# A change to a kernel

A Trainium2 kernel in raw Bass. Each change is traced through the code before it is run; then its result is given, and at the end why.

## The inputs

From the reference program:

~~~python
kernel_name = 'mk_sandwich_d1_jaxref_r8_31ab17'
~~~

The reference program's inputs, by name, type and shape:

~~~text
L0_attn_x: float32 [8, 256, 256]
L0_attn_w_qkv: float32 [3072, 256]
L0_attn_w_o: float32 [256, 2048]
L0_attn_qn_g: float32 [128]
L0_attn_qn_b: float32 [128]
L0_attn_kn_g: float32 [128]
L0_attn_kn_b: float32 [128]
L0_ffn_gate_w: float32 [8, 256]
L0_ffn_w_gate: float32 [8, 256, 176]
L0_ffn_w_up: float32 [8, 256, 176]
L0_ffn_w_down: float32 [8, 176, 256]
L0_ffn_shgate_w: float32 [256]
L0_ffn_shw_gate: float32 [256, 352]
L0_ffn_shw_up: float32 [256, 352]
L0_ffn_shw_down: float32 [352, 256]
~~~

## The kernel

This version passes the check below. Parts that the changes do not touch are left out, as marked.

~~~python
from contextlib import ExitStack
import concourse.bass as bass
from concourse import mybir
ALU = mybir.AluOpType
ACT = mybir.ActivationFunctionType
AXX = mybir.AxisListType.X
F32 = mybir.dt.float32
F32R = mybir.dt.float32r
NB = 8
S = 256
HID = 256
H = 16
# ... lines 13 to 20 left out
NT = NB * S // 128
# ... lines 22 to 60 left out
NPAIR = NT // 2
PAIR = {U1 + 3 + p: p for p in range(NPAIR)}
SEND = U1 + 3 + NPAIR + 4
PPE = 5
PSUM = U1 + NT - UFIRST + 1
WOVEN = 129
def item(q):
    return ITEM.get(q, ("", 0))
# ... lines 69 to 84 left out
def program(nc, x_d, wqkv_d, wo_d, gb_d, sw_d, ew_d, cs_d, const_d, route_d, spare_d, out_d):
    with ExitStack() as ctx:
# ... lines 87 to 98 left out
        X = sb("X", [128, NT, HID])
# ... lines 100 to 135 left out
        pT = pb("pT", 512)
# ... lines 137 to 141 left out
        wo_raw = [X[:, 4 + 2 * (i % 6):6 + 2 * (i % 6), :] for i in range(H // 2)]
# ... lines 143 to 195 left out
        yl = [part(stage, 0, 1024), part(stage, 1024, 1024), part(ropes, 0, 1024), part(ropes, 1024, 1024),
              part(ropes, 2048, 1024), part(ropes, 3648, 1024), part(stage, 2048, 1024), part(stage, 3072, 1024)]
        yl = [y.rearrange("p (t c) -> p t c", t=2) for y in yl]
# ... lines 199 to 206 left out
        mv2 = sb("mv2", [128, 4, 2, 2])
        lr2 = sb("lr2", [128, 4, 2])
        nb2 = sb("nb2", [128, 4, 2])
# ... lines 210 to 225 left out
        pair_row = [y[:, :, 0:HID] for y in yl[:PPE]]
        pair_row += [pSum[p][:, :].rearrange("p (t c) -> p t c", t=2) for p in range(NPAIR - PPE)]
# ... lines 228 to 251 left out
        s_shared, s_y, s_fapp = (sem(n) for n in ("s_shared", "s_y", "s_fapp"))
# ... lines 253 to 258 left out
        s_bn2, s_aggr2, s_h2, s_hUlo, s_fsum, s_fres = (
            sem(n) for n in ("s_bn2", "s_aggr2", "s_h2", "s_hUlo", "s_fsum", "s_fres"))
# ... lines 261 to 267 left out
        s_var, s_lr, s_ovar, s_olr, s_var2, s_lr2, s_nb2, s_qvar, s_rs = (
            sem(n) for n in ("s_var", "s_lr", "s_ovar", "s_olr", "s_var2", "s_lr2", "s_nb2", "s_qvar", "s_rs"))
# ... lines 270 to 280 left out
        def root_of(p):
            return p // 2 if p < 6 else p - 3
        def wait_place(e, x):
            if x < 3:
                e.wait_ge(s_qkv, 4 * NG)
            elif x < 7:
# ... lines 287 to 296 left out
        def _(e):
            e.dma_start(X[:, 0:2, :], x_d[:, 0:2, :]).then_inc(s_dx[0], 16)
# ... lines 299 to 305 left out
            e.dma_start(X[:, 2:4, :], x_d[:, 2:4, :]).then_inc(s_dx[1], 16)
            e.dma_start(X[:, 4:16, :], wo_d[:, 0:12 * HID].rearrange("p (h c) -> p h c", c=HID)).then_inc(s_dwo[0], 16)
            e.wait_ge(s_wo, 2)
            e.dma_start(X[:, 4:8, :], wo_d[:, 12 * HID:].rearrange("p (h c) -> p h c", c=HID)).then_inc(s_dwo[1], 16)
            e.wait_ge(s_wo, H // 2)
            for y in range(2, NB // 2 + 1):
                e.dma_start(X[:, 4 * y - 4:4 * y, :], x_d[:, 4 * y - 4:4 * y, :]).then_inc(s_dx[y], 16)
# ... lines 313 to 353 left out
            for p in range(NPAIR):
                if p == 6:
                    e.wait_ge(s_hU, NT)
                e.dma_start(yl[p], ys_d[4 * 128 * p:4 * 128 * (p + 1), :].rearrange(
                    "(t p k) c -> p t (k c)", t=2, k=2)).then_inc(s_dyl[p], 16)
            for p in range(NPAIR - 1):
                e.wait_ge(s_fres, p + 1)
                e.dma_start(out_d[:, 2 * p:2 * p + 2, :], X[:, 2 * p:2 * p + 2, :]).then_inc(s_out, 16)
            for m in (NT - 2, NT - 1):
                e.wait_ge(s_fres, m - NT + NPAIR + 2)
                e.dma_start(out_d[:, m:m + 1, :], X[:, m:m + 1, :]).then_inc(s_out, 16)
            e.wait_ge(s_out, 16 * (NPAIR + 1))
        @block.tensor
        def _(e):
# ... lines 368 to 372 left out
            def ln1_T(b):
# ... lines 374 to 376 left out
                elif b == 1:
# ... lines 378 to 385 left out
            def places(c):
# ... lines 387 to 392 left out
                elif c == 2:
# ... lines 394 to 406 left out
            def qkv(u, y):
# ... lines 408 to 418 left out
                for kk in range(2):
                    if b == 0 and t == 0 and g == 0 and kk == 0:
                        e.wait_ge(s_wqlo_p, 1)
                    elif b == 0 and t == 0:
# ... lines 423 to 474 left out
            def out_proj(n):
# ... lines 476 to 480 left out
                elif h == 0:
# ... lines 482 to 514 left out
            def u_rows(m):
                if m == 0:
                    e.wait_ge(s_logit, NB - 1)
                elif m == 1:
                    e.wait_ge(s_t2, 2 * NU)
                    e.wait_ge(s_v, NU)
                elif m == UFIRST:
                    e.wait_ge(s_uact, UFIRST)
                elif m == UFIRST + 1:
# ... lines 524 to 530 left out
            def u_gate(m):
# ... lines 532 to 534 left out
                elif m == UFIRST:
# ... lines 536 to 543 left out
            def u_up(m):
# ... lines 545 to 547 left out
                elif m != UFIRST:
# ... lines 549 to 618 left out
            def r_down(j):
# ... lines 620 to 622 left out
                elif j == 1:
# ... lines 624 to 629 left out
            def pair_results(p):
                e.wait_ge(s_dyl[p], 16)
                if p == PPE:
                    e.wait_ge(s_y, NRT)
                elif p == PPE + 1:
# ... lines 635 to 637 left out
                e.matmul(pair_row[p], ident, yl[p][:, :, 0:HID], start=True, stop=False, skip_group_check=True)
                e.matmul(pair_row[p], ident, yl[p][:, :, HID:2 * HID], start=False, stop=False, skip_group_check=True)
            def pair_shared(p):
                e.wait_ge(s_shared, 2 * p + 2)
                e.matmul(pair_row[p], ident, shpair[p].rearrange("p (t c) -> p t c", t=2), start=False, stop=True,
                         skip_group_check=True).then_inc(s_psum, 1)
            def ffn(q):
# ... lines 645 to 653 left out
                elif kind == "U":
# ... lines 655 to 657 left out
                if q == PSUM:
                    pair_results(PPE)
# ... lines 660 to 677 left out
                if q == PSUM:
                    pair_shared(PPE)
                    for p in range(PPE + 1, NPAIR):
# ... lines 681 to 815 left out
        def _(e):
# ... lines 817 to 825 left out
            def spread(t, which):
# ... lines 827 to 829 left out
                elif which == "B":
# ... lines 831 to 861 left out
            def soft_exp(n):
                z = n % 4
                e.wait_ge(s_max, n + 1)
                for t in range(2):
                    a = e.activation(P[:, z, span(t)], P[:, z, span(t)], ACT.Exp, bias=nmx[:, z, t:t + 1], scale=-1.0,
# ... lines 867 to 900 left out
            def ln2_apply(b):
                e.wait_ge(s_nb2, b + 1)
                if b == NB - 1:
                    e.wait_ge(s_slots, 1)
                for t in range(2):
                    a = e.activation(rows[:, 2 * b + t, 0:HID], X[:, 2 * b + t, :], ACT.Identity,
                                     bias=nb2[:, b % 4, t:t + 1], scale=lr2[:, b % 4, t:t + 1])
                a.then_inc(s_h2row, 2)
            def ln2_hi(b):
                e.wait_ge(s_ln2T, b + 1)
                e.wait_ge(s_qkv, min(16 * (b + 2), 4 * NG))
                e.activation(hT[:, (b + 1) % 2, 0, :, :], pB[b].rearrange("p (k c) -> p k c", k=2),
                             ACT.Copy).then_inc(s_h2hi, 1)
            def logit_lo(b):
                e.wait_ge(s_logits, b + 1)
                e.activation(L[:, 2 * b:2 * b + 2, :], pL[b][:, :, NR:2 * NR], ACT.Copy).then_inc(s_lglo, 1)
            def u_rows_hi(m):
                e.wait_ge(s_hU, m + 1)
                if m >= 4:
                    e.wait_ge(s_ugate, m - 3)
                    e.wait_ge(s_uup, m - 3)
                else:
                    e.wait_ge(s_score, NHEAD)
                e.activation(h2T[m][:, 0, :, :], pX2[m].rearrange("p (k c) -> p k c", k=2),
                             ACT.Copy).then_inc(s_hUhi, 1)
            def choice(c):
                a, b = CHUNKS[c]
                e.wait_ge(s_gap, c + 1)
                e.activation(rows[:, a:b, WDIFF:WDIFF + 1].rearrange("p t c -> p (t c)"), gap[c], ACT.Tanh,
                             scale=0.5).then_inc(s_wdiff, 1)
            def shared_gate(a, b):
                e.wait_ge(s_logit, b // 2)
                e.activation(sgate[:, a:b], L[:, a:b, NE:NE + 1].rearrange("p t c -> p (t c)"), ACT.Tanh,
                             scale=0.5).then_inc(s_sgate, 1)
            def u_silu(m):
                e.wait_ge(s_ugate, m + 1)
                if m == UFIRST:
                    e.wait_ge(s_ract, NRT)
                if m >= 2:
                    e.wait_ge(s_uact, m - 1)
                e.activation(sgb[m % 2], pG, ACT.Silu).then_inc(s_usilu, 1)
            def u_hi(m):
                e.wait_ge(s_uT, m + 1)
                if m >= 2:
                    e.wait_ge(s_udown, m - 1)
                e.activation(aTs[m % 2][:, 0, :], pAT, ACT.Copy).then_inc(s_uhi, 1)
            def u_out(m):
                e.wait_ge(s_udown, m + 1)
                if m == 0:
                    e.wait_ge(s_qkT, 2 * NU)
                    e.wait_ge(s_shalf, 1)
                elif m == 14:
                    e.wait_ge(s_shalf, 2)
                e.activation(sh[m], pD, ACT.Copy, scale=sgate[:, m:m + 1]).then_inc(s_shared, 1)
            def x_hi(j):
                e.wait_ge(s_xT, j + 1)
                if j >= 2:
                    e.wait_ge(s_rup, j - 1)
                else:
                    e.wait_ge(s_uup, 1)
                e.activation(xT[j % 2][:, 0, :, :], pX.rearrange("p (k c) -> p k c", k=2),
                             ACT.Copy).then_inc(s_xhi, 1)
            def r_silu(j):
                e.wait_ge(s_rup, j + 1)
                if j >= 2:
                    e.wait_ge(s_ract, j - 1)
                else:
                    e.wait_ge(s_uact, UFIRST)
                e.activation(sgb[j % 2][:, 0:HE], pR[j % 2][:, 0:HE], ACT.Silu).then_inc(s_rsilu, 1)
            def r_hi(j):
                e.wait_ge(s_rT, j + 1)
                if j >= 2:
                    e.wait_ge(s_rdown, j - 1)
                e.activation(aTr[j % 2][:, 0, :], pRT, ACT.Copy).then_inc(s_rhi, 1)
            def r_out(j):
                e.wait_ge(s_rdown, j + 1)
                e.wait_ge(s_wsel, j // 4 + 1)
                if j >= YRING:
                    e.wait_ge(*ys_done(j - YRING))
                e.activation(yb[j % YRING], pY[j % 2], ACT.Copy, scale=wsel[:, j % 16:j % 16 + 1]).then_inc(s_y, 1)
            def last_apply(p):
                e.wait_ge(s_nb2, NB + root_of(p) + 1)
                for t in range(2):
# ... lines 984 to 989 stand in the diff
                before2, g = item(q - 2)
                after, k = item(q + 1)
                before3, f3 = item(q - 3)
                if q == U1 - 1:
                    u_rows_hi(UFIRST)
                if q == U1:
                    r_out(f3)
                    r_hi(h)
                    u_silu(i)
                    r_out(g)
                    u_rows_hi(i + 1)
                    r_out(h)
                elif kind == "U":
                    u_silu(i)
                if kind == "U" and after == "U" and q != U1:
                    u_rows_hi(i + 1)
                if before2 == "U" and q > U1:
                    u_out(g)
                if before == "U" and q > U1:
                    u_hi(h)
                if after == "R":
                    x_hi(k)
                if kind == "R":
                    if before3 == "R":
                        r_out(f3)
                    r_silu(i)
                    if before == "R":
                        r_hi(h)
                p = PAIR.get(q - 1, 0)
                if 0 < p < 6 and p % 2 == 1:
                    last_apply(p - 1)
# ... lines 1021 to 1026 stand in the diff
            e.activation(gb[:, 2:4, :], gb[:, 2:4, :], ACT.Copy, scale=float(D) ** -0.5).then_inc(s_gain, 1)
            wq_hi(0, 1)
            wq_mean(1, 0)
            spread(0, "A")
            spread(0, "C")
            for s in range(WOVEN):
                n = s - LS
                tu, tr = divmod(s - 5, 2)
                if QFIRST <= s <= 2 * NU:
                    rope((s - 1) // 2, (s - 1) % 2)
                if is_head(s, 5) and n % 2 == 0:
                    pv_hi((n - 5) // 2)
                if is_head(s, 4):
                    probs_hi(n - 4)
                if s % 16 == 13 and s // 16 + 1 < NB:
                    ln1_hi(s // 16 + 1)
                fb, fs = divmod(s - LATE - 15, 16)
                if 0 <= fb < NB - 2 and fs == 12:
                    ln2_hi(fb)
                if 0 <= fb < NB - 2 and fs == 14:
                    logit_lo(fb)
                if 0 < s < QFIRST:
                    rope((s - 1) // 2, (s - 1) % 2)
                if 0 <= tu < NU:
                    qT_hi(tu, tr)
                if is_head(s, 1):
                    soft_exp(n - 1)
                if is_head(s, 2):
                    soft_norm(n - 2)
                if 0 <= fb < NB and fs == 0:
                    attn_out(fb)
                if 0 <= fb < NB - 2 and fs == 10:
                    ln2_apply(fb)
                if s == 2:
                    wq_mean(1, 1)
                    spread(1, "A")
                    spread(1, "C")
                if s == 3:
                    spread(0, "B")
                    wq_hi(1, 0)
                if s == 4:
                    wq_hi(1, 1)
                    spread(1, "B")
                for g in (2, 3):
                    for kk in range(2):
                        if s == MEAN[g, kk]:
                            wq_mean(g, kk)
                        if s == HI[g, kk]:
                            wq_hi(g, kk)
                if s in WOS:
                    wo_hi(WOS.index(s))
                if s in SWHI:
                    sw_hi(SWHI.index(s))
                if s == COUNT0 + 1:
                    choice(0)
            probs_hi(117)
            sw_hi(2)
            soft_exp(120)
            qT_hi(62, 0)
            soft_norm(119)
            probs_hi(118)
            pv_hi(58)
            soft_norm(120)
            soft_exp(121)
            soft_norm(121)
            probs_hi(119)
            ew_hi(0)
            qT_hi(62, 1)
            soft_exp(122)
            probs_hi(120)
            ln2_apply(6)
            qT_hi(63, 0)
            pv_hi(59)
            ln2_hi(6)
            soft_exp(123)
            qT_hi(63, 1)
            probs_hi(121)
            ew_hi(1)
            soft_exp(124)
            logit_lo(6)
# ... lines 1107 to 1189 left out
        def _(e):
            def ln1_stats(b):
                e.wait_ge(s_dx[b if b < 2 else b // 2 + 1], 16)
                for t in range(2):
                    a = e.bn_stats(st[:, t, :], X[:, 2 * b + t, :])
# ... lines 1195 to 1199 left out
            def ln1_apply(b):
# ... lines 1201 to 1203 left out
                for t in range(2):
                    a = e.tensor_scalar(hrow[:, t, :], X[:, 2 * b + t, :], mv[:, t, 0:1], lr[:, t:t + 1], ALU.subtract,
                                        ALU.mult)
                a.then_inc(s_hrow, 1)
            def ln1_lo(b):
                e.wait_ge(s_hThi, b + 1)
                e.tensor_tensor(hT[:, b % 2, 1, :, :], pA[:, :].rearrange("p (k c) -> p k c", k=2),
                                f(hT[:, b % 2, 0, :, :]), ALU.subtract).then_inc(s_hT, 1)
            def wq_mean0(kk):
                m = wmean[:, 0, 5 * kk:5 * kk + 5]
                e.wait_ge(s_dwq[kk], 16)
                e.tensor_reduce(m, raw_q[0][:, kk, 0:QKW].rearrange("p (h d) -> p h d", h=5), AXX,
                                ALU.add).then_inc(s_wsum, 1)
                e.wait_ge(s_wsum, kk + 1)
                e.tensor_scalar(m, m, 1.0 / D, None, ALU.mult).then_inc(s_wmean_d, 1)
            def wq_centre(g, kk):
# ... lines 1220 to 1224 left out
                e.tensor_tensor(qk, qk, wmean[:, g, 5 * kk:5 * kk + 5].unsqueeze(2).to_broadcast([128, 5, D]),
                                ALU.subtract).then_inc(s_wcen, 1)
            def wq_lo(g, kk):
                e.wait_ge(s_wqhi, 2 * g + kk + 1)
                e.tensor_tensor(WQ[:, g, 1, kk, :], raw_q[g][:, kk, :], f(WQ[:, g, 0, kk, :]),
                                ALU.subtract).then_inc(s_wqlo_d, 1)
            def put(dst, tab, vec, swapped):
                for z in range(2 if swapped else 1):
                    w = D // 2 if swapped else D
                    v = gb[:, vec:vec + 3:2, w * (1 - z) if swapped else 0:][:, :, 0:w]
                    a = e.tensor_tensor(dst[:, 0:2, w * z:w * z + w],
                                        tab[:, w * z:w * z + w].unsqueeze(1).to_broadcast([128, 2, w]), v, ALU.mult)
# ... lines 1237 to 1244 left out
            def rope_end(u):
# ... lines 1246 to 1248 left out
                e.tensor_tensor(t1[:, z3, :], t1[:, z3, :], t2[:, z, :], ALU.add).then_inc(s_rope_d, 1)
                e.wait_ge(s_rope_d, 1)
                e.wait_ge(s_rs, u + 1)
                e.tensor_tensor(v3, v3, rs[:, z, :].unsqueeze(2).to_broadcast([128, 5, D]),
                                ALU.mult).then_inc(s_rope_d, 1)
# ... lines 1254 to 1256 left out
                e.tensor_tensor(v3, v3, TB[:, u % 2, :, :], ALU.add).then_inc(s_rope, 1)
            def place_read(c):
# ... lines 1259 to 1262 left out
                e.tensor_tensor(place[c], pPos[c], ebase.unsqueeze(1).to_broadcast([128, b - a, NE]),
                                ALU.add).then_inc(s_placed, 1)
            def rope(u, y):
# ... lines 1266 to 1273 left out
                e.tensor_tensor(t1[:, z3, h0 * D:h1 * D], pQ[:, h0 * D:h1 * D],
                                TA[:, t, h0:h1, :].rearrange("p h d -> p (h d)"), ALU.mult)
# ... lines 1276 to 1278 left out
                e.tensor_tensor(dst, src[:, :, ::-1, :], tab, ALU.mult).then_inc(s_t2, 1)
                if y == 1:
                    e.tensor_tensor(vh[:, G % 4, t, 1, :], pQ[:, QKW:GW], f(vh[:, G % 4, t, 0, :]),
                                    ALU.subtract).then_inc(s_v, 1)
            def qT_lo(u, r):
# ... lines 1284 to 1287 left out
                e.tensor_tensor(dst[1], pT[:, 0:n * 128].rearrange("p (h c) -> p h c", h=n), f(dst[0]),
                                ALU.subtract).then_inc(s_qT, 1)
            def soft_max(n):
# ... lines 1291 to 1293 left out
                e.tensor_tensor(P[:, z, span(0)], ps[:, 128:256], mask[:, 128:256], ALU.add).then_inc(s_masked, 1)
                e.tensor_tensor_reduce(P[:, z, span(1)], ps[:, 256:512], mask[:, 0:256], -1.0, 3e38, ALU.add, ALU.min,
                                       nmx[:, z, 1:2])
                e.wait_ge(s_masked, n + 1)
                e.tensor_tensor_reduce(P[:, z, span(0)], ps[:, 0:128], P[:, z, span(0)], -1.0, 3e38, ALU.add, ALU.min,
# ... lines 1299 to 1303 left out
            def probs_lo(n):
                e.wait_ge(s_PThi, n + 1)
                e.tensor_tensor(PT[:, 1, n % 2, :], pP[:, 0:384], f(PT[:, 0, n % 2, :]),
                                ALU.subtract).then_inc(s_PT, 1)
            def pv_lo(i):
                e.wait_ge(s_aThi, i + 1)
                e.tensor_tensor(aT[:, 1, :], pA[:, :], f(aT[:, 0, :]), ALU.subtract).then_inc(s_aT, 1)
            def wo_lo(i):
                e.wait_ge(s_wohi, i + 1)
                e.tensor_tensor(WO[:, 1, 2 * i:2 * i + 2, :], wo_raw[i], f(WO[:, 0, 2 * i:2 * i + 2, :]),
                                ALU.subtract).then_inc(s_wo, 1)
# ... lines 1315 to 1323 left out
            def out_scale(b):
                e.wait_ge(s_olr, b + 1)
                for t in range(2):
                    a = e.tensor_scalar(osb[:, t, :], osb[:, t, :], mv[:, 2 + t, 0:1], lr[:, 2 + t:3 + t], ALU.subtract,
                                        ALU.mult)
                a.then_inc(s_oscale, 1)
            def out_add(b):
                e.wait_ge(s_oscale, b + 1)
                e.tensor_tensor(X[:, 2 * b:2 * b + 2, :], X[:, 2 * b:2 * b + 2, :], osb[:, :, :], ALU.add).then_inc(s_res, 1)
            def router_constants():
                e.wait_ge(s_droute, 16)
                e.tensor_scalar(one[:, :], uptri_raw[:, 0:2], 0.0, 1.0, ALU.mult, ALU.add).then_inc(s_ones, 1)
# ... lines 1336 to 1339 left out
                e.tensor_tensor(rw[:, :, 1, :], rw_raw, f(rw[:, :, 0, :]), ALU.subtract).then_inc(s_ones, 1)
            def ew_lo(x):
                e.wait_ge(s_ewhi, x + 1)
                e.tensor_tensor(ew[x][:, ELO:EW], ew_raw[x % 3][:, 0:EB], f(ew[x][:, 0:EB]),
                                ALU.subtract).then_inc(s_ewlo, 1)
            def ew_half(x):
                b = slice(EB, EH)
                e.wait_ge(s_ewhi, x + 1)
                e.tensor_tensor(ew[x][64:128, b], ew_raw[x % 3][64:128, b], f(ew[x][64:128, b]),
                                ALU.subtract).then_inc(s_ewhalf, 1)
            def shared_half(k, a, b):
                e.wait_ge(s_sgate, k + 1)
                e.tensor_scalar(sgate[:, a:b], sgate[:, a:b], 0.5, 0.5, ALU.mult, ALU.add).then_inc(s_shalf, 1)
# ... lines 1353 to 1356 left out
            def norm_aggr(k):
# ... lines 1358 to 1360 left out
                elif k >= 4:
                    e.wait_ge(s_nb2, NB + root_of(k - NB - 4) + 1)
                for t in range(2):
                    a = e.bn_aggr(mv2[:, k % 4, t, :], st2[:, t, :])
                a.then_inc(s_aggr2, 1)
            def ln2_stats(b):
                e.wait_ge(s_res, b + 1)
                if b >= 1:
                    e.wait_ge(s_aggr2, b)
                for t in range(2):
                    a = e.bn_stats(st2[:, t, :], X[:, 2 * b + t, :])
                a.then_inc(s_bn2, 1)
                norm_aggr(b)
            def ln2_lo(b):
                e.wait_ge(s_h2hi, b + 1)
                e.tensor_tensor(hT[:, (b + 1) % 2, 1, :, :], pB[b].rearrange("p (k c) -> p k c", k=2),
                                f(hT[:, (b + 1) % 2, 0, :, :]), ALU.subtract).then_inc(s_h2, 1)
            def logit(b):
                e.wait_ge(s_lglo, b + 1)
                e.tensor_tensor(L[:, 2 * b:2 * b + 2, :], pL[b][:, :, 0:NR], L[:, 2 * b:2 * b + 2, :],
                                ALU.add).then_inc(s_logit, 1)
            def u_rows_lo(m):
                e.wait_ge(s_hUhi, m + 1)
                e.tensor_tensor(h2T[m][:, 1, :, :], pX2[m].rearrange("p (k c) -> p k c", k=2),
                                f(h2T[m][:, 0, :, :]), ALU.subtract).then_inc(s_hUlo, 1)
            def u_act(m):
# ... lines 1387 to 1390 left out
                e.tensor_tensor(actb[m % 2][:, 0:NSH], sgb[m % 2], pU, ALU.mult).then_inc(s_uact, 1)
            def u_lo(m):
                e.wait_ge(s_uhi, m + 1)
                e.tensor_tensor(aTs[m % 2][:, 1, :], pAT, f(aTs[m % 2][:, 0, :]), ALU.subtract).then_inc(s_ulo, 1)
# ... lines 1395 to 1411 left out
            def route_first(c, y):
# ... lines 1413 to 1415 left out
                e.scalar_tensor_tensor(val[c], val[c], -64.0, iota.unsqueeze(1).to_broadcast([128, b - a, NE]), ALU.mult,
                                       ALU.add).then_inc(s_route, 1)
# ... lines 1418 to 1423 left out
            def route_next(c):
                a, b = CHUNKS[c]
                e.wait_ge(s_chain, 5 * c + 1)
                e.scalar_tensor_tensor(lw[c], oh12[c][:, 0, :, :], -3e38, L[:, a:b, 0:NE], ALU.mult,
                                       ALU.add).then_inc(s_route, 1)
            def route_gap(c):
                a, b = CHUNKS[c]
                e.tensor_tensor(gap[c], m12[c][:, 0, :], m12[c][:, 1, :], ALU.subtract).then_inc(s_gap, 1)
                e.wait_ge(s_chain, 5 * c + 2)
                e.tensor_tensor(oh[:, a:b, :], oh12[c][:, 0, :, :], oh12[c][:, 1, :, :], ALU.add).then_inc(s_oh, 1)
            def route_count(c):
                a, b = CHUNKS[c]
                e.wait_ge(s_oh, c + 1)
                e.tensor_reduce(fresh[c], f(oh[:, a:b, :]).rearrange("p t e -> p e t"), AXX,
                                ALU.add).then_inc(s_chain, 1)
# ... lines 1439 to 1441 left out
                else:
                    e.tensor_tensor(csum[:, c, :], f(csum[:, c - 1, :]), fresh[c], ALU.add).then_inc(s_csum, 1)
# ... lines 1444 to 1448 left out
                route_next(c)
                route_max(c, 1)
                route_first(c, 1)
                route_hot(c, 1)
            def ends(c, col):
                a, b = CHUNKS[c]
                return rows[:, a:b, col:col + 1].rearrange("p t c -> p (t c)")
            def place_own(c):
                a, b = CHUNKS[c]
                e.wait_ge(s_placed, c + 1)
                e.tensor_tensor(prod[c], oh12[c], place[c].unsqueeze(1).to_broadcast([128, 2, b - a, NE]),
                                ALU.mult).then_inc(s_chain, 1)
                e.wait_ge(s_chain, 5 * c + 4)
                e.tensor_reduce(s12[c], prod[c], AXX, ALU.add).then_inc(s_chain, 1)
            def place_ends(c):
                a, b = CHUNKS[c]
                e.wait_ge(s_wdiff, c + 1)
                e.tensor_scalar(ends(c, WSEC), ends(c, WDIFF), -0.5, 0.5, ALU.mult, ALU.add)
                e.wait_ge(s_chain, 5 * c + 5)
                e.tensor_copy(ends(c, SLOT1), s12[c][:, 0, :])
                e.tensor_copy(slots[:, :, a:b], s12[c]).then_inc(s_slots, 1)
            def tile_ends():
                k = 5 * len(CHUNKS)
                e.wait_ge(s_cnt, 1)
                e.tensor_tensor(tl[0], pCnt.unsqueeze(2).to_broadcast([128, NE, 16]),
                                k128.unsqueeze(1).to_broadcast([128, NE, 16]), ALU.is_gt).then_inc(s_chain, 1)
                e.wait_ge(s_chain, k + 1)
                e.tensor_reduce(n8, tl[0], AXX, ALU.add).then_inc(s_chain, 1)
                e.wait_ge(s_chain, k + 2)
                e.tensor_tensor(tl[1], n8.unsqueeze(1).to_broadcast([128, NE, NE]), low8, ALU.mult).then_inc(s_chain, 1)
                e.wait_ge(s_chain, k + 3)
                e.tensor_reduce(end8, tl[1], AXX, ALU.add).then_inc(s_chain, 1)
            def tile_list():
                k = 5 * len(CHUNKS)
                e.wait_ge(s_chain, k + 4)
                e.tensor_tensor(cum39, end8.unsqueeze(1).to_broadcast([128, NRT, NE]),
                                jrow.unsqueeze(2).to_broadcast([128, NRT, NE]), ALU.is_le).then_inc(s_chain, 1)
                e.wait_ge(s_chain, k + 5)
                e.tensor_reduce(ej, cum39, AXX, ALU.add).then_inc(s_chain, 1)
                e.wait_ge(s_chain, k + 6)
                e.tensor_scalar(wj, ej, float(NE - 1), float(EW), ALU.min, ALU.mult).then_inc(s_chain, 1)
                e.tensor_tensor(cum39, cum39, n8.unsqueeze(1).to_broadcast([128, NRT, NE]), ALU.mult).then_inc(s_chain, 1)
                e.wait_ge(s_chain, k + 8)
                e.tensor_scalar(rlist[:, 1, :], wj, float(EAT), None, ALU.add)
                e.tensor_reduce(bj, cum39, AXX, ALU.add).then_inc(s_chain, 1)
                e.wait_ge(s_chain, k + 9)
                e.scalar_tensor_tensor(bj, bj, -128.0, jrow, ALU.mult, ALU.add).then_inc(s_chain, 1)
                e.wait_ge(s_chain, k + 10)
                e.scalar_tensor_tensor(own, ej, float(NTOK), bj, ALU.mult, ALU.add).then_inc(s_chain, 1)
                e.wait_ge(s_chain, k + 11)
                e.tensor_copy(rlist[:, 0, :], own).then_inc(s_list, 1)
            def x_lo(j):
                e.wait_ge(s_xhi, j + 1)
                e.tensor_tensor(xT[j % 2][:, 1, :, :], pX.rearrange("p (k c) -> p k c", k=2),
                                f(xT[j % 2][:, 0, :, :]), ALU.subtract).then_inc(s_xlo, 1)
            def r_act(j):
                e.wait_ge(s_rsilu, j + 1)
                if j >= 2:
                    e.wait_ge(s_rT, j - 1)
                else:
                    wait_scattered(e)
                    e.memset(ractb[j][:, HE:HA + 64], 0.0)
                    e.memset(ractb[j][:, HA + 64 + HE - HA:HP], 0.0)
                e.tensor_tensor(ractb[j % 2][:, 0:HE], sgb[j % 2][:, 0:HE], pR[j % 2][:, HE:NSH], ALU.mult)
                e.tensor_tensor(ractb[j % 2][:, HA + 64:HA + 64 + HE - HA], sgb[j % 2][:, HA:HE],
                                pR[j % 2][:, HE + HA:NSH], ALU.mult).then_inc(s_ract, 1)
            def r_lo(j):
                e.wait_ge(s_rhi, j + 1)
                e.tensor_tensor(aTr[j % 2][:, 1, :], pRT, f(aTr[j % 2][:, 0, :]), ALU.subtract).then_inc(s_rlo, 1)
            def last_sum(p):
                e.wait_ge(s_ysum, p + 1)
                e.wait_ge(s_shared, 2 * p + 2)
                e.tensor_tensor(yl[p][:, :, 0:HID], yl[p][:, :, 0:HID], shpair[p].rearrange("p (t c) -> p t c", t=2),
                                ALU.add).then_inc(s_fsum, 1)
                e.wait_ge(s_fsum, p + 1)
            def last_stats(p):
                if p >= PPE:
                    e.wait_ge(s_psum, p - PPE + 1)
                    e.wait_ge(s_aggr2, NB + p)
                for t in range(2):
# ... lines 1529 to 1544 stand in the diff
                                ALU.add).then_inc(s_fres, 1)
            def ffn(q):
                kind, i = item(q)
                before, h = item(q - 1)
                after, k = item(q + 1)
                if q == U1 - 1:
                    u_rows_lo(UFIRST)
                if q == U1:
                    r_lo(h)
                if kind == "U" and after == "U":
                    u_rows_lo(i + 1)
                if q in PAIR:
                    if PAIR[q] < PPE:
                        last_sum(PAIR[q])
                    last_stats(PAIR[q])
                if before == "U" and q > U1:
                    u_lo(h)
                if kind == "U":
                    u_act(i)
                if after == "R":
                    x_lo(k)
                if kind == "R":
# ... lines 1567 to 1582 stand in the diff
            ln1_apply(0)
            wq_mean0(1)
            wq_centre(0, 1)
            ln1_lo(0)
            wq_lo(0, 1)
            table1("A")
            table1("C")
            for s in range(WOVEN):
                n = s - LS
                tu, tr = divmod(s - 5, 2)
                if is_head(s, 2):
                    soft_rinv(n - 2)
                if is_head(s, 5) and n % 2 == 0:
                    pv_lo((n - 5) // 2)
                if is_head(s, 4):
                    probs_lo(n - 4)
                if s % 16 == 13 and s // 16 + 1 < NB:
                    ln1_lo(s // 16 + 1)
                fb, fs = divmod(s - LATE - 15, 16)
                if 0 <= fb < NB - 2 and fs == 12:
                    ln2_lo(fb)
                if 0 <= fb < NB - 2 and fs == 14:
                    logit(fb)
                if 0 < s < QFIRST:
                    rope((s - 1) // 2, (s - 1) % 2)
                if 0 <= tu < NU:
                    qT_lo(tu, tr)
                if QFIRST <= s <= 2 * NU:
                    rope((s - 1) // 2, (s - 1) % 2)
                if is_head(s, 0):
                    soft_max(n)
                if s % 16 == 6 and s // 16 + 1 < NB:
                    ln1_stats(s // 16 + 1)
                if 0 <= fb < NB - 1:
                    if fs == 1:
                        out_stats(fb)
                    if fs == 7 and fb < NB - 2:
                        ln2_stats(fb)
                if s == 2:
                    wq_centre(1, 0)
                    wq_centre(1, 1)
                if s == 4:
                    wq_lo(1, 0)
                    wq_lo(1, 1)
                    rope_end(1)
                for g in (2, 3):
                    for kk in range(2):
                        if s == CENTRE[g, kk]:
                            wq_centre(g, kk)
                        if s == LO[g, kk]:
                            wq_lo(g, kk)
                if s in WOS:
                    wo_lo(WOS.index(s))
                if s == ZERO:
                    router_constants()
                if s == 108:
                    route_max(0, 0)
                if s == 109:
                    route_first(0, 0)
                if s == 111:
                    route_hot(0, 0)
                if s == 112:
                    route_next(0)
                if s == 113:
                    route_max(0, 1)
                if s == 114:
                    route_first(0, 1)
                if s == 115:
                    route_hot(0, 1)
                if s == 117:
                    route_gap(0)
            probs_lo(117)
            soft_rinv(119)
            soft_max(121)
            soft_rinv(120)
            route_count(0)
            place_own(0)
            place_ends(0)
            out_scale(6)
            pv_lo(58)
# ... lines 1663 to 1778 left out
        def _(e):
            def root(n, src, dst, scale, s_of, s_variance, s_root, k):
                e.wait_ge(*s_of)
                e.tensor_scalar(dst, src, scale, EPS, ALU.mult, ALU.add).then_inc(s_variance, 1)
# ... lines 1783 to 1786 left out
            def rope(u):
# ... lines 1788 to 1793 left out
                e.tensor_tensor(t1[:, z3, :], t1[:, z3, :], t2[:, z, :], ALU.add).then_inc(s_add, 1)
                e.wait_ge(s_add, k)
                e.wait_ge(s_rs, u + 1)
                e.tensor_tensor(v3, v3, rs[:, z, :].unsqueeze(2).to_broadcast([128, 5, D]),
                                ALU.mult).then_inc(s_mul, 1)
# ... lines 1799 to 1803 left out
                e.tensor_tensor(v3, v3, TB[:, t, :, :], ALU.add).then_inc(s_rope, 1)
            def put(dst, tab, vec, swapped):
                for z in range(2 if swapped else 1):
                    w = D // 2 if swapped else D
                    v = gb[:, vec:vec + 3:2, w * (1 - z) if swapped else 0:][:, :, 0:w]
                    a = e.tensor_tensor(dst[:, 0:2, w * z:w * z + w],
                                        tab[:, w * z:w * z + w].unsqueeze(1).to_broadcast([128, 2, w]), v, ALU.mult)
                return a
            def ln1_apply(b):
                e.wait_ge(s_lr, b + 1)
                e.wait_ge(s_ln1T, b)
                for t in range(2):
                    a = e.tensor_scalar(hrow[:, t, :], X[:, 2 * b + t, :], mv[:, t, 0:1], lr[:, t:t + 1], ALU.subtract,
                                        ALU.mult)
                a.then_inc(s_hrow, 1)
            def out_scale(b):
                e.wait_ge(s_olr, b + 1)
                for t in range(2):
                    a = e.tensor_scalar(osb[:, t, :], osb[:, t, :], mv[:, 2 + t, 0:1], lr[:, 2 + t:3 + t], ALU.subtract,
                                        ALU.mult)
                a.then_inc(s_oscale, 1)
            def out_add(b):
                e.wait_ge(s_oscale, b + 1)
                e.tensor_tensor(X[:, 2 * b:2 * b + 2, :], X[:, 2 * b:2 * b + 2, :], osb[:, :, :], ALU.add).then_inc(s_res, 1)
            def out_root(b):
                root(2, mv[:, 2:4, 1], lr[:, 2:4], 1.0, (s_oaggr, b + 1), s_ovar, s_olr, b)
            def norm_root(k):
                e.wait_ge(s_aggr2, k + 1)
                e.tensor_scalar(nb2[:, k % 4, :], mv2[:, k % 4, :, 0], -1.0, None, ALU.mult)
                root(2, mv2[:, k % 4, :, 1], lr2[:, k % 4, :], 1.0, (s_aggr2, k + 1), s_var2, s_lr2, k)
                e.wait_ge(s_lr2, k + 1)
                e.tensor_tensor(nb2[:, k % 4, :], nb2[:, k % 4, :], lr2[:, k % 4, :], ALU.mult).then_inc(s_nb2, 1)
# ... lines 1836 to 1839 left out
            def last_root(p, n):
                k = NB + root_of(p)
                if p >= 4:
                    e.wait_ge(s_fapp, p + n - 4)
# ... lines 1844 to 1846 left out
                e.wait_ge(s_aggr2, NB + p + n)
                e.tensor_scalar(lr2[:, z, :], mv2[:, z, :, 1], 1.0, EPS, ALU.mult, ALU.add).then_inc(s_var2, 1)
                if p < NPAIR - 1:
                    e.tensor_scalar(nb2[:, z, :], mv2[:, z, :, 0], -1.0, None, ALU.mult)
                e.wait_ge(s_var2, k + 1)
                e.tensor_tensor(lr2[:, z, :], lr2[:, z, :], half[:, 0:2 * n].rearrange("p (a b) -> p a b", a=n),
                                ALU.pow).then_inc(s_lr2, 1)
                if p < NPAIR - 1:
                    e.wait_ge(s_lr2, k + 1)
                    e.tensor_tensor(nb2[:, z, :], nb2[:, z, :], lr2[:, z, :], ALU.mult).then_inc(s_nb2, 1)
# ... lines 1857 to 1864 left out
            def sw_lo(i):
                e.wait_ge(s_swhi, i + 1)
                a, b = SWPART[i]
                e.tensor_tensor(sw[1][:, a:b], sw_raw[i], f(sw[0][:, a:b]), ALU.subtract).then_inc(s_swlo, 1)
# ... lines 1869 to 1875 left out
            def r_select(g):
# ... lines 1877 to 1884 left out
                e.tensor_tensor(weq[:, 0:n], ends(SLOT1), own[:, a:b], ALU.subtract).then_inc(s_weq, 1)
# ... lines 1886 to 1888 left out
                e.tensor_tensor(weq[:, 4:4 + n], weq[:, 0:n], ends(WDIFF), ALU.mult).then_inc(s_weq, 1)
                e.wait_ge(s_weq, 4 * g + 3)
                e.tensor_tensor(wsel[:, y:y + n], weq[:, 4:4 + n], ends(WSEC), ALU.add)
                e.tensor_tensor(weq[:, 0:n], weq[:, 0:n], ends(TOK2), ALU.add).then_inc(s_weq, 1)
# ... lines 1893 to 1898 left out
            def last_ysum(p):
                e.wait_ge(s_dyl[p], 16)
                e.tensor_tensor(yl[p][:, :, 0:HID], yl[p][:, :, 0:HID], yl[p][:, :, HID:2 * HID],
                                ALU.add).then_inc(s_ysum, 1)
            def ffn(q):
# ... lines 1904 to 1917 left out
                if q + 3 in PAIR and 3 <= PAIR[q + 3] < PPE:
                    last_ysum(PAIR[q + 3])
                p = PAIR.get(q, 0)
                if 0 < p < 6 and p % 2 == 1:
                    last_root(p - 1, 2)
                elif p >= 6:
# ... lines 1924 to 1928 left out
            e.tensor_tensor(WQ[:, 0, 1, 0, :], raw_q[0][:, 0, :], f(WQ[:, 0, 0, 0, :]),
                            ALU.subtract).then_inc(s_wqlo_p, 1)
# ... lines 1931 to 1933 left out
            for t in range(2):
# ... lines 1935 to 1937 left out
                e.tensor_tensor(TB[:, t, 0:2, :], TB[:, t, 0:2, :], ctmp[:, t, :, :], ALU.add).then_inc(s_tab_p, 1)
# ... lines 1939 to 2076 left out
~~~

## The check

Each version is built for the chip and then run in the instruction-level simulator with its race detector on. The run must end, and the outputs must be finite and agree with the reference within bounds. A version can fail by a data race, a semaphore race, a deadlock, NaN or inf, wrong values, a read of memory that it has not written, or a refusal by the build. The simulator fills memory that was never written with NaN and refuses most reads of bytes that still belong to an earlier tile.

## Change 1, to the kernel above

~~~diff
--- before.py
+++ after.py
@@ -984,6 +984,10 @@
                     a = e.activation(yl[p][:, t, 0:HID], pair_row[p][:, t, :], ACT.Identity, bias=nb2[:, p % 4, t:t + 1],
                                      scale=lr2[:, p % 4, t:t + 1])
                 a.then_inc(s_fapp, 1)
+            def last_centre(p):
+                e.wait_ge(s_fsum, PPE + 2)
+                e.activation(yl[p][:, 1, 0:HID], pair_row[p][:, 1, :], ACT.Identity,
+                             bias=nb2[:, p % 4, 1:2]).then_inc(s_fapp, 1)
             def ffn(q):
                 kind, i = item(q)
                 before, h = item(q - 1)
@@ -1021,6 +1025,8 @@
                     last_apply(p)
                 elif p == 6:
                     last_apply(p)
+                elif p == 7:
+                    last_centre(p)
             wq_hi(0, 0)
             ln1_hi(0)
             e.wait_ge(s_dtab, 32)
@@ -1529,16 +1535,20 @@
                     a = e.bn_stats(st2[:, t, :], pair_row[p][:, t, :])
                 a.then_inc(s_bn2, 1)
                 norm_aggr(NB + p)
-            def last_scale(p):
-                e.wait_ge(s_lr2, NB + root_of(p) + 1)
-                for t in range(2):
-                    a = e.tensor_scalar(yl[p][:, t, 0:HID], pair_row[p][:, t, :], mv2[:, p % 4, t, 0:1],
-                                        lr2[:, p % 4, t:t + 1], ALU.subtract, ALU.mult)
-                a.then_inc(s_fapp, 1)
-            def last_add_tile(p, t):
-                e.wait_ge(s_fapp, p + 1)
-                e.tensor_tensor(X[:, 2 * p + t, :], X[:, 2 * p + t, :], yl[p][:, t, 0:HID],
-                                ALU.add).then_inc(s_fres, 1)
+            def last_mean(p):
+                e.wait_ge(s_aggr2, NB + p + 1)
+                e.tensor_scalar(nb2[:, p % 4, 1:2], mv2[:, p % 4, 1, 0:1], -1.0, None, ALU.mult).then_inc(s_fsum, 1)
+            def last_centre(p):
+                e.tensor_scalar(yl[p][:, 0, 0:HID], pair_row[p][:, 0, :], mv2[:, p % 4, 0, 0:1], None,
+                                ALU.subtract).then_inc(s_fsum, 1)
+            def last_scale_add(p, t):
+                if t == 0:
+                    e.wait_ge(s_lr2, NB + root_of(p) + 1)
+                    e.wait_ge(s_fsum, PPE + 2)
+                else:
+                    e.wait_ge(s_fapp, p + 1)
+                e.scalar_tensor_tensor(X[:, 2 * p + t, :], yl[p][:, t, 0:HID], lr2[:, p % 4, t:t + 1], X[:, 2 * p + t, :],
+                                       ALU.mult, ALU.add).then_inc(s_fres, 1)
             def last_add(p):
                 e.wait_ge(s_fapp, p + 1)
                 e.tensor_tensor(X[:, 2 * p:2 * p + 2, :], X[:, 2 * p:2 * p + 2, :], yl[p][:, :, 0:HID],
@@ -1567,16 +1577,21 @@
                     if before == "R":
                         r_lo(h)
                     r_act(i)
-                p = PAIR.get(q - 2, 0)
-                if 0 < p < 6 and p % 2 == 1:
-                    last_add(p - 1)
-                    last_add(p)
+                p = PAIR.get(q, 0)
+                if p == 3:
+                    last_add(0)
+                    last_add(1)
                 elif p == 6:
-                    last_add(p)
+                    last_add(2)
+                    last_add(3)
                 elif p == 7:
-                    last_scale(p)
+                    last_mean(7)
+                    last_centre(7)
+                    last_add(4)
+                    last_add(5)
+                    last_add(6)
                     for t in range(2):
-                        last_add_tile(p, t)
+                        last_scale_add(7, t)
             ln1_stats(0)
             wq_mean0(0)
             wq_centre(0, 0)
~~~

### Trace

1. The hunks, in order.
- ScalarE gains `last_centre(p)`. It waits `s_fsum`, reads `pair_row[7][:, 1, :]` and `nb2[:, 3, 1:2]`, writes `yl[7][:, 1, 0:HID]` and increments `s_fapp`.
- ScalarE `ffn` calls it when `PAIR.get(q - 1)` is 7.
- VectorE loses `last_scale` and `last_add_tile`. It gains `last_mean` (writes `nb2[:, 3, 1:2]`, `s_fsum`), `last_centre` (PSUM row 0 to `yl[7][:, 0]`, `s_fsum`) and `last_scale_add` (`yl`, `lr2`, `X`, `s_fres`).
- VectorE `ffn` moves the adds: 0 and 1 at p=3, 2 and 3 at p=6, and 4, 5, 6 and the two tiles of 7 at p=7.

2. Constants. NB=8, NT=16, NPAIR=8, PPE=5. `PAIR` maps U1+3+p to p, so p=3, 6, 7 fall at q=U1+6, U1+9, U1+10. `p % 4` is 3 for pair 7. `root_of` gives 3 for p=6 and 4 for p=7.

3. `s_fsum` count. `last_sum(p)` runs for `PAIR[q] < PPE`, five increments, each followed by `e.wait_ge(s_fsum, p + 1)`. `last_mean` brings it to 6 and vector `last_centre` to 7. All printed increments come from VectorE, and `PPE + 2` = 7 is met only when both new instructions have completed. No other increment can fill that value. Closed.

4. `s_fapp` count. ScalarE gives 1 to 6 for pairs 0 to 5 (last two at q=U1+9), 7 for pair 6 at U1+10, and 8 from the new `last_centre` at U1+11. The eighth formerly came from VectorE. `last_add(p)` waits p+1 and tile 1 of pair 7 waits 8. One strict-FIFO engine makes all eight, so no count can be met by the wrong pair.

5. `s_fres` count. Adds run 0, 1, 2, 3, 4, 5, 6, then tiles 14 and 15, for values 1 to 9. The stores wait p+1 for p=0..6, then m-16+8+2 = 8 for m=14 and 9 for m=15. Each store waits for the add of its own rows.

6. Can `last_mean` read `mv2` too early? `norm_aggr(15)` is issued by `last_stats(7)` earlier in the same `ffn`, and `e.wait_ge(s_aggr2, NB + p + 1)` is 16, its increment. Vector `last_centre` follows that wait. The Trainium skill warns that the drain does not protect a same-engine scalar operand, but here the semaphore does.

7. Does writing `nb2[:, 3, 1:2]` race with an old reader? Pool `last_root(2, 2)` wrote slots for pairs 2 and 3, and `last_apply(3)` reads slot 3, then makes `s_fapp` 4. VectorE executes `last_add(3)`, waiting `s_fapp` 4, at U1+9, before `last_mean` at U1+10. The Pool write precedes that apply through `s_nb2`. For p=7 Pool skips `nb2` because of `if p < NPAIR - 1`; pair 6 belongs to slot 2. The definition of `z` is left out, but pair numbers index the slots in the readers. The write is ordered.

8. PSUM bank of pair 7. VectorE reads row 0 in `last_centre`; ScalarE reads row 1 of the same `pSum[2]`. By the Trainium skill's PSUM page, two engines reading one bank and quadrant at once collide. Can they overlap? ScalarE waits 7, which is the completion of the VectorE read. After it VectorE issues only `last_add` and `last_scale_add`, whose operands are `X`, `yl` and `lr2`, all SBUF. TensorE finished this bank: `last_stats(7)` waits `s_psum` 3, the increment on the final matmul of pair 7. No overlap. ScalarE's `last_apply(6)` may run beside VectorE's read of pair 7, but it reads `pSum[1]`, as it could already beside `last_stats(7)`.

9. `yl[7]` as destination. Its last readers are the identity matmuls, which complete in order before `s_psum` 3. VectorE writes tile 0 after that wait; ScalarE writes tile 1 after `s_fsum` 7, hence after it too. The tiles are disjoint columns. `last_ysum` covers only pairs below PPE. Closed.

10. Reads of `last_scale_add`. Tile 0 waits `s_lr2` 8+4+1 = 13, the increment of `last_root(7, 1)` (k=12), and `s_fsum` 7 for its own `yl` write. Tile 1 waits `s_fapp` 8 for ScalarE's write; `lr2` was already covered. Pool overwrites `lr2` slot 3 only after `s_fapp` 7+1-4 = 4, so after `last_apply(3)`.

11. Deadlock through the moved adds. At U1+6 VectorE waits `s_fapp` 1 and 2, as before. At U1+9 it waits 3 and 4, produced at ScalarE U1+7 from `s_nb2` 10. `last_root(2, 2)` needs `s_aggr2` 12, from VectorE's stats of pair 3 at U1+6. At U1+10 it waits up to 7: `last_apply(6)` needs `s_nb2` 12, from `last_root(6, 1)`, needing `s_aggr2` 15 (VectorE U1+9) and `s_fapp` 3. All producers precede the waits.

12. Could the earlier block at U1+10 hold back shared work still due on VectorE? `last_stats(7)` already needs `s_psum` 3, hence `s_shared` 16, hence every `u_down`, whose `u_act` and `u_lo` inputs are therefore already done. The wait on 8 needs ScalarE `last_centre`, which needs only VectorE's earlier 7. Pool's root for pair 7 needs `s_aggr2` 16 and `s_fapp` 4. No cycle.

13. Does ScalarE reach q=U1+11? Its driving loop is left out. VectorE formerly did pair 7 at U1+12 and `SEND` is U1+15, which suggests the range extends far enough, without proving it.

14. Delayed adds of pairs 2 and 3: each `yl[p]` is a separate piece, not rewritten, and only the output stores consume `s_fres`. Nothing is overwritten meanwhile.

15. Legality and values. `nb2[:, 3, 1:2]` and `mv2[:, 3, 1, 0:1]` are both [128,1]. Data operands are [128,256] fp32. `scalar_tensor_tensor` has two SBUF inputs from partition 0, a pointer scalar there too, and an output exactly over `in1`. ScalarE computes x+(-mean), VectorE x-mean; both are then multiplied by the root and added to X. This is the old formula with the same rounding points. Identity is already used by `last_apply`.

16. Weighing. No fault is found. The riskiest new access is ScalarE's read of `pair_row[7][:, 1, :]` in the bank VectorE has just read; `e.wait_ge(s_fsum, PPE + 2)` closes it. The remaining doubt is the unprinted ScalarE loop range. The forecast is a pass.

Verdict before the run: it passes the check (chance of passing: 93 in 100).

### Result

The version passed the check.

## Why change 1 passed

A near version failed with a data race:

~~~text
PsumBankConflict: PSUM bank conflict (core 0): Activation READ(pT) and the earlier DVE READ(pT) both use PSUM bank 2, partitions 0-31, and nothing orders them: the earlier instruction is DVE instruction #1921 and engine Activation is only synchronized with DVE instructions through #1919.
[cut]
~~~

From that version to this one:

~~~diff
--- before.py
+++ after.py
@@ -986,5 +986,5 @@
                 a.then_inc(s_fapp, 1)
             def last_centre(p):
-                e.wait_ge(s_fsum, PPE + 1)
+                e.wait_ge(s_fsum, PPE + 2)
                 e.activation(yl[p][:, 1, 0:HID], pair_row[p][:, 1, :], ACT.Identity,
                              bias=nb2[:, p % 4, 1:2]).then_inc(s_fapp, 1)
@@ -1587,6 +1587,6 @@
                 elif p == 7:
                     last_mean(7)
+                    last_centre(7)
                     last_add(4)
-                    last_centre(7)
                     last_add(5)
                     last_add(6)
~~~

The place most easily broken is pair 7's PSUM bank. VectorE's `last_centre(7)` reads `pair_row[p][:, 0, :]`, and ScalarE's `last_centre` reads `pair_row[p][:, 1, :]` of the same `pSum[2]`. The rows differ, but bank and partitions are shared. The message treats two reads as a conflict, and the PSUM page agrees that read against read in one bank and quadrant collides.

The line that keeps it right is ScalarE's `e.wait_ge(s_fsum, PPE + 2)`. Five `last_sum` calls and `last_mean` make 6; VectorE's centre read makes 7. Afterwards VectorE issues only SBUF adds.

The near version waited for `PPE + 1`, which `last_mean` alone meets. Its message says ScalarE was synchronized with DVE only through #1919 while the read was #1921. With `last_add(4)` between them there, #1919 is likely `last_mean`, #1921 the centre read, and `pT` the tensor behind `pSum[2]`; its alias lines are left out. The raised wait is what orders the reads. Moving `last_centre(7)` ahead of `last_add(4)` lets ScalarE start sooner; no run is shown of the raised wait with the old placement, nor of the old wait with the new placement.

On a chip. No chip run of this version is shown, and a pass in the simulator leaves that open.

The trace in hindsight. The forecast was right. Step 8 decided it, using step 3's count: `PPE + 2` = 7 is met only after VectorE's read of row 0, and the remaining VectorE work is in SBUF. The near run shows that an earlier count leaves exactly such a pair of reads unordered. Step 13 rested on the left-out ScalarE loop; the pass settles it, since the eighth `s_fapp` must arrive for tile 1's add. Step 7 rested on pair numbers for Pool's unprinted `z`; the race-free run supports that reading.

To carry over. When one PSUM tile's reads are split between VectorE and ScalarE, check that the second engine's wait counts the completion of the first engine's read of that bank, and not merely the preparation of an operand; disjoint columns and read-only access do not help.
